# A change to a kernel

A Trainium2 kernel in raw Bass. Each change is traced through the code before it is run; then its result is given, and at the end why.

## The inputs

From the reference program:

~~~python
kernel_name = 'mk_seq_preln_d1_jaxref_r4_4c0f5b'
~~~

The reference program's inputs, by name, type and shape:

~~~text
L0_attn_x: float32 [2, 4096, 256]
L0_attn_Wq: float32 [256, 256]
L0_attn_Wk: float32 [256, 256]
L0_attn_Wv: float32 [256, 256]
L0_attn_Wo: float32 [256, 256]
L0_attn_Wf1: float32 [256, 16]
L0_attn_Wf2: float32 [16, 256]
L0_attn_Wg1: float32 [256, 16]
L0_attn_Wg2: float32 [16, 256]
L0_attn_norm_weight: float32 [256]
L0_ffn_w_q: float32 [256, 2048]
L0_ffn_bn_gamma: float32 [2048]
L0_ffn_bn_beta: float32 [2048]
L0_ffn_keys: float32 [8, 64, 2, 128]
L0_ffn_down_embed: float32 [4096, 256]
L0_ffn_up_embed: float32 [4096, 256]
~~~

## The kernel

This version passes the check below. Parts that the changes do not touch are left out, as marked.

~~~python
import concourse.bass as bass
from concourse import mybir
from contextlib import ExitStack
BATCH, SEQ, E = 2, 4096, 256
HEADS, D = 16, 16
P = 128
TOKENS = BATCH * SEQ
EG = E // P
TILE = 512
SUB = TILE // P
STEPS = SEQ // TILE
LN_EPS = 1e-5
FH, KD, TOPK, KEYS = 8, 128, 8, 64
QG = 2 * FH
QC = QG * KD
SIMS = QG * KEYS
EHI, ELO = 128, 32
CAND = 20
PAIRS = P // 2
NQ = 4
# ... lines 21 to 27 stand in the diff
SIM_STEPS = 14
ROUNDER = 1.5 * 2.0 ** 23
SMALLEST = 2.0 ** -100
SUBTILES = TOKENS // P
f32 = mybir.dt.float32
f16 = mybir.dt.float16
bf16 = mybir.dt.bfloat16
u32 = mybir.dt.uint32
ALU = mybir.AluOpType
ACT = mybir.ActivationFunctionType
AX = mybir.AxisListType
PP_STEPS = 13
# ... lines 40 to 44 left out
def inner(ap, n):
    if len(ap.shape) == 2:
        return ap.rearrange("p (a o) -> p a o", o=1).broadcast_to([ap.shape[0], ap.shape[1], n])
    return ap.rearrange("p a (b o) -> p a b o", o=1).broadcast_to([*ap.shape, n])
def pairs(eng, dst, a, b):
    eng.tensor_tensor(dst[:, :, 0:8], inner(a[:, :, 0], 8), b[:, :, 0:8], ALU.add)
    eng.tensor_tensor(dst[:, :, 8:12], inner(a[:, :, 1], 4), b[:, :, 0:4], ALU.add)
    for r in (2, 3):
        eng.tensor_tensor(dst[:, :, 8 + 2 * r:10 + 2 * r], inner(a[:, :, r], 2), b[:, :, 0:2], ALU.add)
    eng.tensor_tensor(dst[:, :, 16:20], a[:, :, 4:8], inner(b[:, :, 0], 4), ALU.add)
def attention(nc, x, wq, wk, wv, wo, wf1, wf2, wg1, wg2, norm_w, c_ident, c_sel, c_red, c_bm, down, x1_dram, x2t_dram,
# ... lines 56 to 59 left out
    with ExitStack() as ctx:
        def sb(name, shape, dt=f32):
            return ctx.enter_context(nc.sbuf_tensor(name, shape, dt))
        def ps(name, shape):
            return ctx.enter_context(nc.psum_tensor(name, shape, f32))
        def sem(name):
            return ctx.enter_context(nc.semaphore(name))
# ... lines 67 to 77 left out
        w_parts = [sb(f"w_parts{k}", [P, 2, EG, w.shape[2]], f16) for k, w in enumerate(w_all)]
# ... lines 79 to 97 left out
        xt = sb("xt", [P, 2, EG, TILE], f16)
# ... lines 99 to 121 left out
        x2t = sb("x2t", [P, SUB, 2 * EG, P], f16)
        pp = [ps(f"pp{i}", [P, TILE]) for i in range(2)]
        vb = [ps(f"vb{i}", [P, TILE]) for i in range(2)]
        o_ps = ps("o_ps", [P, TILE])
        fb = ps("fb", [P, TILE])
        pm = ps("pm", [P, EG, TILE])
# ... lines 128 to 174 left out
        def none_before(n):
            return isinstance(n, int) and n == 0
# ... lines 177 to 183 left out
        def _(sp):
# ... lines 185 to 207 left out
            def stack(n, b):
                if not (isinstance(n, int) and n < 2):
                    sp.wait_ge(s_vb, (n - 1) * UNITS)
                sp.wait_ge(s_vsplit, n + 1)
                for q in range(4):
                    for part in range(3):
                        sp.dma_start(v_s[b][part * QUAD:(part + 1) * QUAD, q],
                                     v_p[q * QUAD:(q + 1) * QUAD, part]).then_inc(s_vs, 16)
# ... lines 216 to 218 left out
            sp.dma_start(stage[:], down.rearrange("(p l) c -> p l c", l=ELO)).then_inc(s_down, 16)
# ... lines 220 to 298 left out
        def _(act):
            def evac(n, b, step, out, func, scale=1.0):
                act.wait_ge(s_ppfull, n * PP_STEPS + step + 1)
                nc.scalar.activation(out, pp[(b * PP_STEPS + step) % 2][0:out.shape[0], :], func,
# ... lines 303 to 319 left out
            def turned(n, b):
                for c in range(EG):
                    evac(n, b, c, xt[:, 0, c, :], ACT.Copy, XSCALE)
            def values(n, b):
# ... lines 324 to 326 left out
                for g in range(EG):
                    act.wait_ge(s_ppfull, n * PP_STEPS + 3 + g)
                    bank = pp[(b * PP_STEPS + 2 + g) % 2]
                    nc.scalar.activation(v_f[:, g, :], bank[:], ACT.Copy, scale=w_scl[:, 4:5])
                    nc.scalar.activation(v_p[:, 0, g, :], bank[:], ACT.Copy, scale=w_scl[:, 4:5]).then_inc(s_ppfree, 1)
                evac(n, b, 4, low[:], ACT.Copy, w_scl[0:48, 5:6])
            def second_part(n):
                for g in range(EG):
                    act.wait_ge(s_vr, n * EG + g + 1)
                    nc.scalar.activation(v_p[:, 1, g, :], v_r[:, g, :], ACT.Copy).then_inc(s_v2, 1)
# ... lines 337 to 345 left out
            def forget(n, b, g):
                if not (none_before(n) and g == 0):
                    act.wait_ge(s_scan, n * UNITS + g * D)
                nc.scalar.activation(fb[:], f_s[b][:, g, :], ACT.Copy).then_inc(s_fb, 1)
            def tail_sq(n, g):
                act.wait_ge(s_og, n * EG + g + 1)
                ts = slice(g * TILE, (g + 1) * TILE)
# ... lines 353 to 358 left out
            def tail_x2t(n):
                if not none_before(n):
                    act.wait_ge(s_x2st, n * 16)
                for c in range(EG):
                    act.wait_ge(s_x2tp, n * EG + c + 1)
                    i = nc.scalar.activation(x2t[:, :, c, :], pm[:, c, :].rearrange("p (s t) -> p s t", t=P), ACT.Copy,
# ... lines 365 to 396 left out
            for k, w in enumerate(w_all):
                nc.scalar.activation(w_parts[k][:, 0], w[:], ACT.Copy, scale=w_scl[:, k:k + 1]).then_inc(s_wh, 1)
# ... lines 399 to 417 left out
        def _(dve):
# ... lines 419 to 470 left out
            def tail_ogn(n, g):
                if g == 0:
                    dve.wait_ge(s_rms, n + 1)
                ts = slice(g * TILE, (g + 1) * TILE)
                nc.vector.tensor_tensor(og[:, ts], og[:, ts], sq[:, ts], ALU.mult).then_inc(s_ogn, 1)
            def tail_x1(n, half):
# ... lines 477 to 481 left out
                ss = slice(2 * half, 2 * half + 2)
                i = nc.vector.tensor_tensor(x1[:, ss, :].rearrange("p s e -> p (s e)"), pm[:, half, :],
                                            x_res[:, ss, :].rearrange("p s e -> p (s e)"), ALU.add)
# ... lines 485 to 580 left out
        def _(pe):
# ... lines 582 to 588 left out
            def pp_bank(n, b, step):
                if step >= 2 or not none_before(n):
                    pe.wait_ge(s_ppfree, n * PP_STEPS + step - 1)
                return pp[(b * PP_STEPS + step) % 2]
            def head(n, b, step, halves=(0, 1)):
                bank = pp_bank(n, b, step) if 0 in halves else pp[(b * PP_STEPS + step) % 2]
                if step < 2:
                    pe.wait_ge(s_xn, n + 1)
                    for s in range(SUB):
                        i = nc.tensor.transpose(bank[:, s * P:(s + 1) * P], xn[:, s, step * P:(step + 1) * P], ident[:])
                elif step < 9:
                    if step == 2 and 0 in halves:
# ... lines 601 to 603 left out
                    k = 0 if step < 4 else 1 if step == 4 else 2 if step < 7 else 3
                    g = step - (2, 4, 5, 7)[k]
                    cols = slice(0, 48) if step == 4 else slice(g * P, (g + 1) * P)
                    for c in halves:
                        for wpart, xpart in ((0, 0), (0, 1), (1, 0)):
                            i = nc.tensor.matmul(bank[0:cols.stop - cols.start, :], w_parts[k][:, wpart, c, cols],
                                                 xt[:, xpart, c, :], start=c == 0 and wpart == xpart,
                                                 stop=c == EG - 1 and wpart == 1)
                else:
                    if step == 9:
                        pe.wait_ge(s_ppfree, n * PP_STEPS + 5)
                    g = (step - 9) % EG
                    r = 0 if step < 11 else 32
# ... lines 617 to 690 left out
            for step in range(PP_STEPS):
                head(0, 0, step)
# ... lines 693 to 711 left out
def fold(nc, fw_q, gamma, beta, keys, up, c_route, cacc, stage, res):
    m_w, m_c, ones3, ident, down_t, up_s, iota, iotav, iotac, fold_f, sides, scl = res
    with ExitStack() as ctx:
        def sb(name, shape, dt=f32):
            return ctx.enter_context(nc.sbuf_tensor(name, shape, dt))
        def ps(name, shape):
            return ctx.enter_context(nc.psum_tensor(name, shape, f32))
        def sem(name):
            return ctx.enter_context(nc.semaphore(name))
        fq = sb("fq", [P, EG, QC])
        kn = sb("kn", [KEYS, FH, 2, KD])
        kt = sb("kt", [P, QG, KEYS])
        kts = sb("kts", [P, QG, KEYS])
        wt = sb("wt", [P, QG, E])
        yw = sb("yw", [P, 2, 2, E])
        gam = sb("gam", [P, QG])
        bet = sb("bet", [P, QG])
# ... lines 729 to 731 left out
        var = sb("var", [P, QG])
        mean = sb("mean", [P, QG])
        mh = sb("mh", [P, QG])
        s_bn = sb("s_bn", [P, QG])
        cst = sb("cst", [P, QG])
        cst3 = sb("cst3", [P, QG, 3])
        mf = sb("mf", [P, EG, SIMS])
        cf = sb("cf", [3, SIMS])
        cr = sb("cr", [3, SIMS])
        c1 = sb("c1", [3, SIMS], bf16)
        c2 = sb("c2", [3, SIMS], bf16)
        c3 = sb("c3", [3, SIMS], bf16)
        route = sb("route", [P, ROUTE])
# ... lines 745 to 748 left out
        bank = [ps(f"fb{i}", [P, 512]) for i in range(4)]
        ps_mx = ps("ps_mx", [P, 512])
# ... lines 751 to 773 left out
        NKEYT = QG // 8
        NWT = QG // 2
        NDT = EG * ELO // 4
        BY_ACT = NKEYT + NWT
        NUP = 4
        @block.sync
        def _(sp):
# ... lines 781 to 784 left out
            sp.dma_start(route[:], c_route).then_inc(s_ld, 16)
            sp.wait_ge(s_de, NDT)
            sp.dma_start(stage[:], up.rearrange("(p l) c -> p l c", l=ELO)).then_inc(s_up, 16)
# ... lines 788 to 794 left out
        def _(act):
            for j in range(NKEYT):
                act.wait_ge(s_pe, j + 1)
                nc.scalar.activation(kt[:, j * 8:j * 8 + 8, :].rearrange("p a b -> p (a b)"), bank[j % 2][:],
                                     ACT.Copy).then_inc(s_ea, 1)
            for j in range(NWT):
                act.wait_ge(s_pe, NKEYT + j + 1)
                nc.scalar.activation(wt[:, j * 2:j * 2 + 2, :].rearrange("p a b -> p (a b)"), bank[(NKEYT + j) % 2][:],
                                     ACT.Copy).then_inc(s_ea, 1)
            act.wait_ge(s_ds, 1)
            for j in range(NDT):
                act.wait_ge(s_de, j + 1)
                c, l4 = j % EG, j // EG
                nc.scalar.activation(down_t[:, 0, c, l4 * 4:l4 * 4 + 4, :].rearrange("p a b -> p (a b)"),
                                     bank[2 + j % 2][:], ACT.Copy, scale=scl[:, 0:1]).then_inc(s_dh, 1)
            for j in range(4):
                act.wait_ge(s_mm, j + 1)
                c, half = j % EG, j // EG
                nc.scalar.activation(mf[:, c, half * 512:(half + 1) * 512], bank[j][:], ACT.Copy).then_inc(s_mf, 1)
            act.wait_ge(s_us, 1)
            for j in range(NUP):
                if j == 1:
                    act.wait_ge(s_ms, 1)
                    nc.scalar.activation(m_w[:, 0], mf[:], ACT.Copy, scale=scl[:, 2:3]).then_inc(s_mh, 1)
                ls = slice(j * ELO // NUP, (j + 1) * ELO // NUP)
                nc.scalar.activation(up_s[:, 0, ls], stage[:, ls], ACT.Copy, scale=scl[:, 4:5]).then_inc(s_uh, 1)
        @block.tensor
        def _(pe):
            step = [0]
            def take(i):
                i.then_inc(s_pe, 1)
                step[0] += 1
            def free():
                if 2 <= step[0] < BY_ACT + 2:
                    pe.wait_ge(s_ea, step[0] - 1)
                elif step[0] >= 2:
                    pe.wait_ge(s_ev, step[0] - 1 - BY_ACT)
                return bank[step[0] % 2]
            def largest(k):
                pe.wait_ge(s_mx, k + 1)
                nc.tensor.transpose(ps_mx[0:1, 0:P], mx[:, 2:3], ident[:]).then_inc(s_mt, 1)
                pe.wait_ge(s_sc, k + 1)
                nc.tensor.matmul(ps_mx[:, 256:258], onesr[:], mx1[:, 2:4], start=True, stop=True).then_inc(s_bc, 1)
            largest(0)
            pe.wait_ge(s_ld, 16 * LOADS)
            for j in range(NKEYT):
                b = free()
                for i in range(8):
                    g = j * 8 + i
                    last = nc.tensor.transpose(b[:, i * KEYS:(i + 1) * KEYS], kn[:, g % FH, g // FH, :], ident[0:KEYS, 0:KEYS])
# ... lines 845 to 866 left out
            pe.wait_ge(s_ev, step[0] - BY_ACT)
# ... lines 868 to 882 left out
            for g in range(QG):
# ... lines 884 to 888 left out
            pe.wait_ge(s_ev, step[0] - BY_ACT)
            pe.wait_ge(s_dl, NDT)
            for j in range(4):
                c, half = j % EG, j // EG
                for i in range(8):
                    g = half * 8 + i
                    last = nc.tensor.matmul(bank[j][:, i * KEYS:(i + 1) * KEYS], wt[:, g, c * P:(c + 1) * P], kts[:, g, :],
                                            start=True, stop=True)
                last.then_inc(s_mm, 1)
            largest(1)
            for half in range(2):
                pe.wait_ge(s_mf, half + 1)
                for i in range(8):
                    g = half * 8 + i
                    last = nc.tensor.matmul(bank[half][0:3, i * KEYS:(i + 1) * KEYS], cst3[:, g, :], kt[:, g, :],
                                            start=True, stop=True)
                last.then_inc(s_mm, 1)
            largest(2)
        @block.vector
        def _(dve):
            step = [BY_ACT]
            def full():
                dve.wait_ge(s_pe, step[0] + 1)
                step[0] += 1
                return bank[(step[0] - 1) % 2]
            def magnitude(matrix):
                nc.vector.tensor_reduce(mx[:, 2:3], matrix, AX.X, ALU.max, apply_absolute_value=True).then_inc(s_mx, 1)
            def scale(k, turn):
                dve.wait_ge(s_mt, turn + 1)
# ... lines 918 to 921 left out
                nc.vector.tensor_scalar(e1[0:1, 0:1], mx1[0:1, 1:2].bitcast(u32), 0x7F800000, None, ALU.bitwise_and)
                dve.drain()
                nc.vector.tensor_scalar(mx1[0:1, 2:3].bitcast(u32), e1[0:1, 0:1], -1.0, float((2 * 127 + 13) << 23),
                                        ALU.mult, ALU.add)
                nc.vector.tensor_scalar(mx1[0:1, 3:4].bitcast(u32), e1[0:1, 0:1], float(13 << 23), None, ALU.subtract)
                dve.drain().then_inc(s_sc, 1)
                dve.wait_ge(s_bc, turn + 1)
                return nc.vector.tensor_copy(scl[:, 2 * k:2 * k + 2], ps_mx[:, 256:258])
            nc.vector.memset(onesr[:], 1.0)
            magnitude(stage[:].rearrange("p a b -> p (a b)"))
            scale(0, 0).then_inc(s_ds, 1)
            nc.vector.tensor_scalar(mcol[:], cacc[:, :, E], 1.0 / TOKENS, None, ALU.mult).then_inc(s_v, 1)
# ... lines 934 to 941 stand in the diff
            for j in range(NDT):
                dve.wait_ge(s_dh, j + 1)
                c, l4 = j % EG, j // EG
                nc.vector.scalar_tensor_tensor(down_t[:, 1, c, l4 * 4:l4 * 4 + 4, :].rearrange("p a b -> p (a b)"),
                                               bank[2 + j % 2][:], scl[:, 0:1],
                                               down_t[:, 0, c, l4 * 4:l4 * 4 + 4, :].rearrange("p a b -> p (a b)"),
                                               ALU.mult, ALU.subtract).then_inc(s_dl, 1)
            nc.vector.tensor_copy(cacc[:, 1, 0:P], full()[:, 0:P]).then_inc(s_ev, 1)
            nc.vector.tensor_copy(mrow[0:1, :], full()[0:1, 0:E]).then_inc(s_ev, 1)
            dve.drain()
            b = full()
            nc.vector.scalar_tensor_tensor(cc[:], cacc[:, :, 0:E], 1.0 / TOKENS,
# ... lines 954 to 965 left out
            nc.vector.tensor_copy(mean[:], full()[:, 0:QG]).then_inc(s_ev, 1)
# ... lines 967 to 970 left out
            nc.vector.tensor_tensor(kts[:], kt[:], inner(s_bn[:], KEYS), ALU.mult)
# ... lines 972 to 974 left out
            nc.vector.tensor_copy(cst3[:], inner(cst[:], 3))
# ... lines 976 to 986 left out
            nc.vector.tensor_scalar(cf[:], cf[:], scl[0:3, 2:3], XSCALE, ALU.mult, ALU.mult)
# ... lines 988 to 995 left out
            nc.vector.tensor_scalar(m_c[:], c1[:], ident[0:3, 0:1], None, ALU.mult)
            dve.drain()
            nc.vector.scalar_tensor_tensor(m_c[:], c2[:], ident[0:3, 1:2], m_c[:], ALU.mult, ALU.add)
            dve.drain()
            nc.vector.scalar_tensor_tensor(m_c[:], c3[:], ident[0:3, 2:3], m_c[:], ALU.mult, ALU.add)
            for j in range(NUP):
                if j == 1:
                    dve.wait_ge(s_mh, 1)
                    nc.vector.scalar_tensor_tensor(m_w[:, 1], mf[:], scl[:, 2:3], m_w[:, 0], ALU.mult, ALU.subtract)
                dve.wait_ge(s_uh, j + 1)
                ls = slice(j * ELO // NUP, (j + 1) * ELO // NUP)
                nc.vector.scalar_tensor_tensor(up_s[:, 1, ls], stage[:, ls], scl[:, 4:5], up_s[:, 0, ls],
                                               ALU.mult, ALU.subtract)
            nc.vector.tensor_scalar(scl[:, 6:7], scl[:, 1:2], 1.0 / XSCALE, None, ALU.mult)
            nc.vector.tensor_scalar(scl[:, 7:8], scl[:, 3:4], 1.0 / XSCALE, None, ALU.mult)
            nc.vector.tensor_scalar(scl[:, 8:9], scl[:, 0:1], GSCALE, None, ALU.mult)
            nc.vector.scalar_tensor_tensor(scl[:, 9:10], scl[:, 1:2], 1.0 / (GSCALE * PSCALE), scl[:, 5:6], ALU.mult, ALU.mult)
def experts(nc, x1_dram, x2t_dram, out, stage, res):
    m_w, m_c, ones3, ident, down_t, up_s, iota, iotav, iotac, fold_f, sides, scl = res
    x1_v = x1_dram.rearrange("(m p) e -> p m e", p=P)
    x2t_v = x2t_dram.rearrange("m p k t -> p m k t")
    with ExitStack() as ctx:
        def sb(name, shape, dt=f32):
            return ctx.enter_context(nc.sbuf_tensor(name, shape, dt))
        def ps(name, shape):
            return ctx.enter_context(nc.psum_tensor(name, shape, f32))
        def sem(name):
            return ctx.enter_context(nc.semaphore(name))
        xs = [sb(f"exs{i}", [P, 2, EG, P], f16) for i in range(2)]
        xt = [sb(f"ext{i}", [P, 2, EG, P], f16) for i in range(2)]
# ... lines 1026 to 1031 stand in the diff
        i8 = sb("i8", [P, QG, TOPK], u32)
        ix = sb("ix", [P, FH, TOPK])
        iy = sb("iy", [P, FH, TOPK])
        cand = sb("cand", [P, FH, CAND])
        code = sb("code", [P, FH, CAND])
        top = sb("top", [P, FH, TOPK])
        pos = sb("pos", [P, FH, TOPK], u32)
        posh = sb("posh", [P, FH, TOPK], f16)
        oh = sb("oh", [P, FH, TOPK, CAND], f16)
        ohc = sb("ohc", [P, FH, TOPK, CAND])
        ex = sb("ex", [P, FH, TOPK])
        rs = sb("rs", [P, FH])
        pf = sb("pf", [P, FH, TOPK])
        ecode = sb("ecode", [P, FH * TOPK])
# ... lines 1046 to 1068 stand in the diff
        s_oh = sem("e_oh")
        s_dec = sem("e_dec")
        s_ohc = sem("e_ohc")
        s_ec = sem("e_ec")
        s_pf = sem("e_pf")
        s_rt = sem("e_rt")
        s_rtp = sem("e_rtp")
        s_tr = sem("e_tr")
        s_rtt = sem("e_rtt")
        s_uh = sem("e_uh")
        s_oc = sem("e_oc")
        s_a = sem("e_a")
        s_g = sem("e_g")
        s_h = sem("e_h")
        s_gh = sem("e_gh")
        s_gp = sem("e_gp")
# ... lines 1085 to 1091 stand in the diff
        def later(it, i, k):
            return it + (i + k) // 2, (i + k) % 2
        def early(m):
            return isinstance(m, int) and m < 2
        def passes(eng, period):
            def body(it, first, left):
                for i in range(2):
                    period(it * 2 + i, it, i, first and i == 0, left - i)
            body(0, True, SUBTILES)
            with nc.Fori(1, SUBTILES // 2 - 2, engines=bass.OrderedEngineSet([eng.engine]), hint_back_edge=True) as it:
                body(it, False, SUBTILES)
            body(SUBTILES // 2 - 2, False, 4)
            body(SUBTILES // 2 - 1, False, 2)
        block = ctx.enter_context(nc.Block())
        @block.sync
        def _(sp):
            def load_xs(m, i):
                reach(sp, s_sim, m - 1)
                sp.dma_start(xs[i][:].rearrange("p a c t -> p (a c t)"),
                             x2t_v[:, bass.ds(m, 1), :, :].rearrange("p m k t -> p (m k t)")).then_inc(s_xs[i], 16)
            def load_xt(m, i):
                reach(sp, s_h, (m - 1) * AG)
                sp.dma_start(xt[i][:].rearrange("p a c t -> p (a c t)"),
                             x2t_v[:, bass.ds(m, 1), :, :].rearrange("p m k t -> p (m k t)")).then_inc(s_xt[i], 16)
            def load_x1(m, i):
                reach(sp, s_y, m - 1)
                sp.dma_start(x1[i][:], x1_v[:, bass.ds(m, 1), :].rearrange("p m e -> p (m e)")).then_inc(s_x1[i], 16)
            def store(m, i):
                sp.wait_ge(s_y, m + 1)
                sp.dma_start(out[bass.ts(m, P), :], y[i][:]).then_inc(s_st, 16)
            load_xs(0, 0)
            load_xs(1, 1)
            load_xt(0, 0)
# ... lines 1125 to 1127 left out
            def period(m, it, i, first, left):
                if left > 2:
                    load_xt(m + 2, i)
                if left > 4:
# ... lines 1132 to 1136 left out
            store(SUBTILES - 2, 0)
            store(SUBTILES - 1, 1)
            sp.wait_ge(s_st, 16 * SUBTILES)
        @block.gpsimd
        def _(pool):
            def decode(m):
                pool.wait_ge(s_simu, m + 1)
                nc.gpsimd.tensor_tensor(held_p[:], held_q[:], held_q[:], ALU.mult)
                nc.gpsimd.tensor_scalar(ix[:], i8[:, 0:FH, :], float(KEYS), None, ALU.mult)
                nc.gpsimd.tensor_copy(iy[:], i8[:, FH:QG, :])
# ... lines 1147 to 1149 left out
            def lookup(m, half):
                if half == 0:
                    pool.wait_ge(s_oh, m + 1)
                    reach(pool, s_ec, m)
                hs = slice(half * FH // 2, (half + 1) * FH // 2)
                nc.gpsimd.tensor_tensor(ohc[:, hs], oh[:, hs], code[:, hs].rearrange("p h (o c) -> p h o c", o=1).broadcast_to(
                    [P, FH // 2, TOPK, CAND]), ALU.mult).then_inc(s_ohc, 1)
            def routed(m):
                pool.wait_ge(s_ec, m + 1)
                pool.wait_ge(s_pf, m + 1)
                reach(pool, s_rtp, m)
                nc.gpsimd.tensor_tensor(held_p[:], held_q[:], held_q[:], ALU.mult)
                nc.gpsimd.tensor_copy(rt[:, 2], pf[:].rearrange("p h k -> p (h k)"))
                nc.gpsimd.tensor_scalar(eh[:], ecode[:], 1.0 / ELO, None, ALU.mult)
                pool.drain()
                nc.gpsimd.tensor_tensor(rt[:, 3], pf[:].rearrange("p h k -> p (h k)"), rt[:, 2], ALU.subtract)
                nc.gpsimd.tensor_scalar(eh[:], eh[:], -(ELO - 1) / (2.0 * ELO), ROUNDER, ALU.add, ALU.add)
# ... lines 1167 to 1170 left out
                nc.gpsimd.tensor_scalar(el[:], eh[:], float(ELO), None, ALU.mult)
                pool.drain()
                nc.gpsimd.tensor_tensor(rt[:, 1], ecode[:], el[:], ALU.subtract).then_inc(s_rt, 1)
            def low(m, i, j, left):
                pool.wait_ge(s_gp, m * AG + j + 1)
                if left > 1 or j < 4:
                    if j % 2:
                        pool.wait_ge(s_oc, NQ * m + j // 2 + 3)
                    else:
                        pool.wait_ge(s_uh, NQ * m + j // 2 + 3)
                ts = slice(j * 16, (j + 1) * 16)
                nc.gpsimd.tensor_tensor(gp[i][:, 1, :, ts], gh[i][:, j], gp[i][:, 0, :, ts], ALU.subtract).then_inc(s_gl, 1)
# ... lines 1183 to 1190 left out
            def period(m, it, i, first, left):
                if left > 2:
                    lookup(m + 2, 0)
                low(m, i, 0, left)
                if left > 2:
                    lookup(m + 2, 1)
                low(m, i, 1, left)
                if left > 2:
                    routed(m + 2)
                low(m, i, 2, left)
                low(m, i, 3, left)
                if left > 3:
                    decode(m + 3)
                for j in range(4, AG):
                    low(m, i, j, left)
            passes(pool, period)
        @block.scalar
        def _(act):
            def softmax_exp(m):
                act.wait_ge(s_top, m + 1)
                nc.scalar.activation(ex[:], ex[:], ACT.Exp, scale=scl[:, 7:8]).then_inc(s_exp, 1)
            def pad(m):
                act.wait_ge(s_rt, m + 1)
                reach(act, s_tr, m)
# ... lines 1215 to 1226 stand in the diff
                    reach(act, s_gl, (m - 1) * AG)
                nc.scalar.activation(gh[i][:, :, 4 * j:4 * j + 4, :].rearrange("p k l t -> p l k t"),
                                     ps_h[j % 2][:].rearrange("p l (k t) -> p l k t", t=16),
                                     ACT.Gelu_apprx_tanh, scale=scl[:, 6:7]).then_inc(s_gh, 1)
            def high(m, i, j):
                act.wait_ge(s_g, m * AG + j + 1)
                if j == 0:
# ... lines 1234 to 1247 stand in the diff
                for j in range(AG):
# ... lines 1249 to 1255 stand in the diff
                    if left > 3 and j == 5:
                        softmax_exp(m + 3)
                    if left > 2 and j == 7:
                        pad(m + 2)
            passes(act, period)
        @block.tensor
        def _(pe):
            def sims(m, it, i, lo, hi):
                if lo == hi:
# ... lines 1265 to 1287 stand in the diff
                if j == 0:
                    pe.wait_ge(s_xt[i], it * 16 + 16)
                reach(pe, s_gh, m * AG + j - 1)
                for k in range(4):
                    out_k, l = ps_h[j % 2][:, k, :], 4 * j + k
                    for c in range(EG):
                        nc.tensor.matmul(out_k, down_t[:, 0, c, l, :], xt[i][:, 0, c, :], start=c == 0, stop=False)
                        nc.tensor.matmul(out_k, down_t[:, 0, c, l, :], xt[i][:, 1, c, :], start=False, stop=False)
# ... lines 1296 to 1312 stand in the diff
                    pe.wait_ge(s_gl, m * AG + AG)
                    reach(pe, s_y, m)
                for l in range(4 * j, 4 * j + 4):
                    nc.tensor.matmul(ps_o[:, 0:E], gp[i][:, 0, l, :], up_s[:, 0, l, :], start=l == 0, stop=False)
                    nc.tensor.matmul(ps_o[:, 0:E], gp[i][:, 0, l, :], up_s[:, 1, l, :], start=False, stop=False)
                    last = nc.tensor.matmul(ps_o[:, 0:E], gp[i][:, 1, l, :], up_s[:, 0, l, :], start=False, stop=l == ELO - 1)
                if j == AG - 1:
                    last.then_inc(s_o, 1)
            sims(0, 0, 0, 0, SIM_STEPS)
# ... lines 1322 to 1328 stand in the diff
                if not early(m):
                    combine(m - 2, i, AG - 1)
# ... lines 1331 to 1337 stand in the diff
                        hidden(m + 1, *later(it, i, 1), j)
# ... lines 1339 to 1363 stand in the diff
                for h in range(FH):
                    nc.vector.max(top[:, h, :], cand[:, h, :])
                dve.drain()
                nc.vector.tensor_tensor(ex[:], top[:], inner(top[:, :, 0], TOPK), ALU.subtract).then_inc(s_top, 1)
            def places(m):
                for h in range(FH):
                    nc.vector.max_index(pos[:, h, :], top[:, h, :], cand[:, h, :])
            def marks(m):
                dve.drain()
                nc.vector.tensor_copy(posh[:], pos[:])
                dve.drain()
                reach(dve, s_ohc, 2 * m)
                nc.vector.tensor_tensor(oh[:], inner(posh[:], CAND),
                                        iotac[:].rearrange("p (o a c) -> p o a c", o=1, a=1).broadcast_to([P, FH, TOPK, CAND]),
                                        ALU.is_equal).then_inc(s_oh, 1)
            def normal(m):
# ... lines 1380 to 1384 left out
                reach(dve, s_rt, m)
                nc.vector.scalar_tensor_tensor(pf[:], ex[:], PSCALE, inner(rs[:], TOPK), ALU.mult, ALU.mult).then_inc(s_pf, 1)
            def experts_of(m):
                dve.wait_ge(s_ohc, 2 * m + 2)
                reach(dve, s_rt, m)
                nc.vector.tensor_reduce(ecode[:].rearrange("p (h k) -> p h k", k=TOPK), ohc[:], AX.X, ALU.add).then_inc(s_ec, 1)
            def whole(table):
                n = table.shape[1]
                return table[:].rearrange("p (o b d) -> p o b d", o=1, d=DUP).broadcast_to([P, CP, n // DUP, DUP])
            def along(c, row, n):
                return rtt[c][:, row].rearrange("p b (o d) -> p b o d", o=1).broadcast_to([P, CP, n // DUP, DUP])
            def split(ap):
                return ap.rearrange("p b (n d) -> p b n d", d=DUP)
            def high_hot(m, c):
                dve.wait_ge(s_rtt, NQ * m + c + 1)
# ... lines 1400 to 1414 stand in the diff
                dve.wait_ge(s_x1[i], it * 16 + 16)
# ... lines 1416 to 1424 stand in the diff
                normal(m)
                marks(m)
                if m < 2:
                    experts_of(m)
            high_hot(0, 0)
            low_hot(0, 0)
            high_hot(0, 1)
            low_hot(0, 1)
            def period(m, it, i, first, left):
                gate(m, i, 0)
# ... lines 1435 to 1456 stand in the diff
                    best(m + 3)
                if left > 1:
                    high_hot(m + 1, 0)
                gate(m, i, 5)
                if left > 3:
                    places(m + 3)
                if left > 1:
                    low_hot(m + 1, 0)
                gate(m, i, 6)
                if left > 3:
                    normal(m + 3)
                    marks(m + 3)
                if left > 1:
                    high_hot(m + 1, 1)
                gate(m, i, 7)
                if left > 1:
                    low_hot(m + 1, 1)
            passes(dve, period)
            finish(SUBTILES - 2, SUBTILES // 2 - 1, 0)
            finish(SUBTILES - 1, SUBTILES // 2 - 1, 1)
def build(nc, x, wq, wk, wv, wo, wf1, wf2, wg1, wg2, norm_w, fw_q, gamma, beta, keys, down, up,
          c_ident, c_sel, c_red, c_bm, c_route, out):
    x1_dram = nc.dram_tensor("x1_dram", (TOKENS, E), f32, kind="Internal").ap()
    x2t_dram = nc.dram_tensor("x2t_dram", (SUBTILES, P, 2 * EG, P), f16, kind="Internal").ap()
    with ExitStack() as ctx:
        cacc = ctx.enter_context(nc.sbuf_tensor("cacc", [P, EG, E + 1], f32))
        ident = ctx.enter_context(nc.sbuf_tensor("ident", [P, P], f32))
        stage = ctx.enter_context(nc.sbuf_tensor("stage", [P, ELO, E], f32))
        attention(nc, x, wq, wk, wv, wo, wf1, wf2, wg1, wg2, norm_w, c_ident, c_sel, c_red, c_bm, down, x1_dram, x2t_dram,
                  cacc, ident, stage)
        def sb(name, shape, dt=f32):
            return ctx.enter_context(nc.sbuf_tensor(name, shape, dt))
        res = (
            sb("m_w", [P, 2, EG, SIMS], f16),
            sb("m_c", [3, SIMS], bf16),
            sb("ones3", [3, P], bf16),
            ident,
# ... lines 1494 to 1500 stand in the diff
            sb("scl", [P, 10]),
        )
        fold(nc, fw_q, gamma, beta, keys, up, c_route, cacc, stage, res)
        experts(nc, x1_dram, x2t_dram, out.rearrange("b t e -> (b t) e"), stage, res)
INPUTS = ["L0_attn_x", "L0_attn_Wq", "L0_attn_Wk", "L0_attn_Wv", "L0_attn_Wo", "L0_attn_Wf1", "L0_attn_Wf2", "L0_attn_Wg1",
          "L0_attn_Wg2", "L0_attn_norm_weight", "L0_ffn_w_q", "L0_ffn_bn_gamma", "L0_ffn_bn_beta", "L0_ffn_keys",
          "L0_ffn_down_embed", "L0_ffn_up_embed"]
def constants():
    import numpy as np
    k, m = np.arange(P)[:, None, None], np.arange(P)[None, None, :]
    dv = np.arange(D)[None, :, None]
    row, i = np.arange(3 * QUAD)[:, None, None] % QUAD, np.arange(4)[None, :, None]
    sel = (row // 4 == m // D) & (row % 4 == i)
    red = (k // D == m // D) & (m % D == dv)
    bm = np.arange(P)[:, None] // D == np.arange(P)[None, :] // D
# ... lines 1516 to 1523 stand in the diff
    f = np.float32
    return {
        "c_ident": np.eye(P, dtype=f),
        "c_sel": sel.reshape(3 * QUAD, -1).astype(f),
        "c_red": red.reshape(P, -1).astype(f) * f(D ** -0.5),
        "c_bm": bm.astype(f) * f(1.0 / D),
        "c_route": route.astype(f),
    }
def kernel(**inputs):
    import numpy as np
    import concourse.bacc as bacc
    from concourse.bass_utils import run_bass_kernel_spmd
    nc = bacc.Bacc("TRN2", target_bir_lowering=False, num_devices=1)
    arrays = {f"in_{n}": np.ascontiguousarray(inputs[n]) for n in INPUTS} | constants()
    wv = arrays["in_L0_attn_Wv"].reshape(E, EG, HEADS // EG, 4, 4).transpose(0, 1, 3, 2, 4)
    arrays["in_L0_attn_Wv"] = np.ascontiguousarray(wv.reshape(E, E))
# ... lines 1540 to 1544 left out
~~~

## The check

Each version is built for the chip and then run in the instruction-level simulator with its race detector on. The run must end, and the outputs must be finite and agree with the reference within bounds. A version can fail by a data race, a semaphore race, a deadlock, NaN or inf, wrong values, a read of memory that it has not written, or a refusal by the build. The simulator fills memory that was never written with NaN and refuses most reads of bytes that still belong to an earlier tile.

## Change 1, to the kernel above

~~~diff
--- before.py
+++ after.py
@@ -21,7 +21,7 @@
 CP = PAIRS // NQ
 DUP = 16
 AG = P // 16
-ROUTE = EHI + 2 * ELO + PAIRS + 2 + CAND
+ROUTE = EHI + ELO + PAIRS + 2 + CAND
 XSCALE = 1024.0
 PSCALE = 16384.0
 GSCALE = 2.0 ** -24
@@ -934,8 +934,8 @@
             dve.wait_ge(s_ld, 16 * LOADS)
             nc.vector.memset(ones3[:], 1.0)
             nc.vector.tensor_copy(iota[:], route[:, 0:EHI])
-            nc.vector.tensor_copy(iotav[:], route[:, EHI:EHI + 2 * ELO])
-            nc.vector.tensor_copy(fold_f[:], route[:, EHI + 2 * ELO:EHI + 2 * ELO + PAIRS])
+            nc.vector.tensor_copy(iotav[:], route[:, EHI:EHI + ELO])
+            nc.vector.tensor_copy(fold_f[:], route[:, EHI + ELO:EHI + ELO + PAIRS])
             nc.vector.tensor_copy(sides[:], route[:, ROUTE - CAND - 2:ROUTE - CAND])
             nc.vector.tensor_copy(iotac[:], route[:, ROUTE - CAND:ROUTE])
             dve.drain()
@@ -1026,6 +1026,7 @@
         x1 = [sb(f"ex1{i}", [P, E]) for i in range(2)]
         y = [sb(f"ey{i}", [P, E]) for i in range(2)]
         held = sb("held", [P, 1])
+        held_i = sb("held_i", [P, 1])
         held_p = sb("held_p", [P, 1])
         held_q = sb("held_q", [P, 1])
         s8 = sb("s8", [P, QG, TOPK])
@@ -1046,23 +1047,27 @@
         eh = sb("eh", [P, FH * TOPK])
         el = sb("el", [P, FH * TOPK])
         rt = sb("rt", [P, 4, FH * TOPK], f16)
+        ss = [sb(f"ss{i}", [P, SIMS]) for i in range(2)]
+        rtf = sb("rtf", [P, 4, PAIRS], f16)
         rtp = sb("rtp", [P, 4, 2, FH * TOPK], f16)
         rtt = [sb(f"rtt{c}", [P, 4, CP, DUP], f16) for c in range(NQ)]
         uh = [sb(f"uh{c}", [P, CP, EHI], f16) for c in range(NQ)]
-        vl = [sb(f"vl{c}", [P, 2, CP, 2 * ELO], f16) for c in range(NQ)]
+        vl = [sb(f"vl{c}", [P, 2, CP, ELO], f16) for c in range(NQ)]
         gp = [sb(f"gp{i}", [P, 2, ELO, P], f16) for i in range(2)]
         gh = [stage[:].rearrange("p (i l) (b t) -> p i (l b) t", i=2, t=P)[:, i].rearrange(
             "p (k l) (b t) -> p k (l b) t", k=AG, t=16) for i in range(2)]
-        ps_s = ps("ps_s", [P, SIMS])
+        ps_s = ps("ps_s", [P, 512])
         ps_h = [ps(f"ps_h{i}", [P, 4, P]) for i in range(2)]
-        ps_a = [ps(f"ps_a{i}", [P, 2, 8, ELO]) for i in range(2)]
-        ps_t = ps("ps_t", [P, 512])
+        ps_a = [ps(f"ps_a{i}", [P, 2, 8, ELO]) for i in range(4)]
         ps_o = ps("ps_o", [P, 512])
         s_xs = [sem(f"e_xs{i}") for i in range(2)]
         s_xt = [sem(f"e_xt{i}") for i in range(2)]
         s_x1 = [sem(f"e_x1{i}") for i in range(2)]
         s_st = sem("e_st")
+        s_simh = sem("e_simh")
         s_sim = sem("e_sim")
+        s_ss = sem("e_ss")
+        s_rtf = sem("e_rtf")
         s_simu = sem("e_simu")
         s_top = sem("e_top")
         s_exp = sem("e_exp")
@@ -1085,7 +1090,7 @@
         s_gl = sem("e_gl")
         s_o = sem("e_o")
         s_y = sem("e_y")
-        SIM_AT = (0, 0, 0, 0, 0, 0, 5, 10, SIM_STEPS)
+        SIM_AT = (0, 4, 7, 7, 7, 7, 11, 14, SIM_STEPS)
         def reach(eng, sem_, n):
             if not (isinstance(n, int) and n <= 0):
                 eng.wait_ge(sem_, n)
@@ -1215,12 +1220,17 @@
                 for b in range(2):
                     last = nc.scalar.activation(rtp[:, :, b, :], rt[:], ACT.Copy, scale=sides[:, b:b + 1])
                 last.then_inc(s_rtp, 1)
+            def similar(m, i, side):
+                act.wait_ge(s_simh, 2 * m + side + 1)
+                reach(act, s_simu, m - 1)
+                nc.scalar.activation(ss[i][:, side * 512:(side + 1) * 512], ps_s[:], ACT.Copy).then_inc(s_ss, 1)
+            def folded(m):
+                act.wait_ge(s_tr, m + 1)
+                nc.scalar.activation(rtf[:].rearrange("p a b -> p (a b)"), ps_s[:, 0:4 * PAIRS], ACT.Copy).then_inc(s_rtf, 1)
             def turned(m, c):
-                if c == 0:
-                    act.wait_ge(s_tr, m + 1)
+                act.wait_ge(s_rtf, m + 1)
                 reach(act, s_oc, NQ * (m - 1) + c + 1)
-                part = ps_t[:, 0:4 * PAIRS].rearrange("p (a b) -> p a b", a=4)[:, :, c * CP:(c + 1) * CP]
-                nc.scalar.activation(rtt[c][:], inner(part, DUP), ACT.Copy).then_inc(s_rtt, 1)
+                nc.scalar.activation(rtt[c][:], inner(rtf[:, :, c * CP:(c + 1) * CP], DUP), ACT.Copy).then_inc(s_rtt, 1)
             def gelu(m, i, j):
                 act.wait_ge(s_h, m * AG + j + 1)
                 if j == 0:
@@ -1234,14 +1244,23 @@
                     reach(act, s_o, m - 1)
                 ts = slice(j * 16, (j + 1) * 16)
                 nc.scalar.activation(gp[i][:, 0, :, ts], gh[i][:, j], ACT.Copy).then_inc(s_gp, 1)
+            for side in range(2):
+                similar(0, 0, side)
             for j in range(AG):
                 gelu(0, 0, j)
+            for side in range(2):
+                similar(1, 1, side)
             softmax_exp(0)
             pad(0)
+            folded(0)
+            for side in range(2):
+                similar(2, 0, side)
             softmax_exp(1)
             turned(0, 0)
             turned(0, 1)
             turned(0, 2)
+            for side in range(2):
+                similar(3, 1, side)
             pad(1)
             softmax_exp(2)
             def period(m, it, i, first, left):
@@ -1249,7 +1268,11 @@
                     high(m, i, j)
                     if j == 1:
                         turned(m, 3)
+                    if left > 4 and j in (2, 7):
+                        similar(m + 4, i, j // 7)
                     if left > 1:
+                        if j == 3:
+                            folded(m + 1)
                         if j in (3, 5, 7):
                             turned(m + 1, j // 2 - 1)
                         gelu(m + 1, 1 - i, j)
@@ -1265,23 +1288,31 @@
                     return
                 if lo == 0:
                     pe.wait_ge(s_xs[i], it * 16 + 16)
-                    reach(pe, s_simu, m)
+                    reach(pe, s_ss, 2 * m)
+                if lo <= 7 < hi:
+                    reach(pe, s_rtf, m - 2)
+                    pe.wait_ge(s_ss, 2 * m + 1)
                 for step in range(lo, hi):
                     side, k = step // 7, step % 7
                     cols = slice(side * 512, (side + 1) * 512)
                     if k == 0:
-                        last = nc.tensor.matmul(ps_s[:, cols], ones3[:], m_c[:, cols], start=True, stop=False)
+                        last = nc.tensor.matmul(ps_s[:], ones3[:], m_c[:, cols], start=True, stop=False)
                     else:
                         c, (xpart, wpart) = (k - 1) // 3, ((0, 0), (0, 1), (1, 0))[(k - 1) % 3]
-                        last = nc.tensor.matmul(ps_s[:, cols], xs[i][:, xpart, c, :], m_w[:, wpart, c, cols], start=False,
+                        last = nc.tensor.matmul(ps_s[:], xs[i][:, xpart, c, :], m_w[:, wpart, c, cols], start=False,
                                                 stop=k == 6)
+                    if k == 6:
+                        last.then_inc(s_simh, 1)
                 if hi == SIM_STEPS:
-                    last.then_inc(s_sim, 1)
-            def turn(m):
+                    pe.drain().then_inc(s_sim, 1)
+            def turn(m, left):
                 pe.wait_ge(s_rtp, m + 1)
-                reach(pe, s_rtt, NQ * m)
+                if left > 4:
+                    pe.wait_ge(s_ss, 2 * m + 7)
+                else:
+                    pe.wait_ge(s_ss, 2 * SUBTILES)
                 for q in range(4):
-                    last = nc.tensor.matmul(ps_t[:, q * PAIRS:(q + 1) * PAIRS], rtp[:, q].rearrange("p b k -> p (b k)"), fold_f[:],
+                    last = nc.tensor.matmul(ps_s[:, q * PAIRS:(q + 1) * PAIRS], rtp[:, q].rearrange("p b k -> p (b k)"), fold_f[:],
                                             start=True, stop=True)
                 last.then_inc(s_tr, 1)
             def hidden(m, it, i, j):
@@ -1296,17 +1327,27 @@
                         last = nc.tensor.matmul(out_k, down_t[:, 1, c, l, :], xt[i][:, 0, c, :], start=False,
                                                 stop=c == EG - 1)
                 last.then_inc(s_h, 1)
+            def gate_row(j, n, b, part):
+                c, p = j // 2, j % 2 * 8 + n
+                rows = slice(b * FH * TOPK, (b + 1) * FH * TOPK)
+                return nc.tensor.matmul(ps_a[j % 4][:, b, n, :], uh[c][rows, p, :], vl[c][rows, part, p, :], start=part == 0,
+                                        stop=part == 1)
             def weights(m, j):
-                c = j // 2
                 if j % 2 == 0:
-                    pe.wait_ge(s_oc, NQ * m + c + 1)
-                reach(pe, s_g, m * AG + j - 1)
+                    pe.wait_ge(s_oc, NQ * m + j // 2 + 1)
+                reach(pe, s_g, m * AG + j - 3)
+                before = j > 0 or not (isinstance(m, int) and m == 0)
                 for n in range(8):
-                    p = (j % 2) * 8 + n
-                    to = ps_a[j % 2][:, :, n, :]
                     for part in range(2):
-                        last = nc.tensor.matmul(to, uh[c][:, p, :], vl[c][:, part, p, :].rearrange("p (b l) -> p b l", l=ELO),
-                                                start=part == 0, stop=part == 1)
+                        gate_row(j, n, 0, part)
+                        if before:
+                            last = gate_row((j - 1) % AG, n, 1, part)
+                if before:
+                    last.then_inc(s_a, 1)
+            def weights_end():
+                for n in range(8):
+                    for part in range(2):
+                        last = gate_row(AG - 1, n, 1, part)
                 last.then_inc(s_a, 1)
             def combine(m, i, j):
                 if j == 0:
@@ -1322,7 +1363,7 @@
             for j in range(AG):
                 hidden(0, 0, 0, j)
             sims(1, 0, 1, 0, SIM_STEPS)
-            turn(0)
+            turn(0, 0)
             sims(2, 1, 0, 0, SIM_STEPS)
             sims(3, 1, 1, 0, SIM_STEPS)
             def period(m, it, i, first, left):
@@ -1331,7 +1372,7 @@
                 for j in range(AG):
                     weights(m, j)
                     if left > 1 and j == 3:
-                        turn(m + 1)
+                        turn(m + 1, left)
                     if left > 4:
                         sims(m + 4, *later(it, i, 4), SIM_AT[j], SIM_AT[j + 1])
                     if left > 1:
@@ -1339,25 +1380,26 @@
                     if j and not first:
                         combine(m - 1, 1 - i, j - 1)
             passes(pe, period)
+            weights_end()
             combine(SUBTILES - 2, 0, AG - 1)
             for j in range(AG):
                 combine(SUBTILES - 1, 1, j)
         @block.vector
         def _(dve):
-            def largest(m):
-                dve.wait_ge(s_sim, m + 1)
+            def largest(m, i):
+                dve.wait_ge(s_ss, 2 * m + 2)
                 nc.vector.memset(held[:], 0.0)
                 for g in range(QG):
-                    nc.vector.max(s8[:, g, :], ps_s[:, g * KEYS:(g + 1) * KEYS])
+                    nc.vector.max(s8[:, g, :], ss[i][:, g * KEYS:(g + 1) * KEYS])
             def sums(m):
                 dve.drain()
                 pairs(nc.vector, cand, s8[:, 0:FH, :], s8[:, FH:QG, :])
-            def indices(m, lo, hi):
+            def indices(m, i, lo, hi):
                 if lo == 0:
                     reach(dve, s_dec, m)
-                    nc.vector.memset(held[:], 0.0)
+                    nc.vector.memset(held_i[:], 0.0)
                 for g in range(lo, hi):
-                    last = nc.vector.max_index(i8[:, g, :], s8[:, g, :], ps_s[:, g * KEYS:(g + 1) * KEYS])
+                    last = nc.vector.max_index(i8[:, g, :], s8[:, g, :], ss[i][:, g * KEYS:(g + 1) * KEYS])
                 if hi == QG:
                     last.then_inc(s_simu, 1)
             def best(m):
@@ -1400,15 +1442,15 @@
                 reach(dve, s_a, (m - 1) * AG + 2 * c + 2)
                 nc.vector.tensor_tensor(split(uh[c][:]), whole(iota), along(c, 0, EHI), ALU.is_equal).then_inc(s_uh, 1)
             def low_hot(m, c):
-                nc.vector.tensor_tensor(split(vl[c][:, 1]), whole(iotav), along(c, 1, 2 * ELO), ALU.is_equal)
-                dve.drain()
-                nc.vector.tensor_tensor(split(vl[c][:, 0]), split(vl[c][:, 1]), along(c, 2, 2 * ELO), ALU.mult)
-                nc.vector.tensor_tensor(split(vl[c][:, 1]), split(vl[c][:, 1]), along(c, 3, 2 * ELO), ALU.mult).then_inc(s_oc, 1)
+                nc.vector.tensor_tensor(split(vl[c][:, 1]), whole(iotav), along(c, 1, ELO), ALU.is_equal)
+                dve.drain()
+                nc.vector.tensor_tensor(split(vl[c][:, 0]), split(vl[c][:, 1]), along(c, 2, ELO), ALU.mult)
+                nc.vector.tensor_tensor(split(vl[c][:, 1]), split(vl[c][:, 1]), along(c, 3, ELO), ALU.mult).then_inc(s_oc, 1)
             def gate(m, i, j):
                 dve.wait_ge(s_a, m * AG + j + 1)
                 if j == 0:
                     dve.wait_ge(s_gh, m * AG + AG)
-                nc.vector.scalar_tensor_tensor(gh[i][:, j], ps_a[j % 2][:].rearrange("p b n l -> p l (b n)"), scl[:, 8:9],
+                nc.vector.scalar_tensor_tensor(gh[i][:, j], ps_a[j % 4][:].rearrange("p b n l -> p l (b n)"), scl[:, 8:9],
                                                gh[i][:, j], ALU.mult, ALU.mult).then_inc(s_g, 1)
             def finish(m, it, i):
                 dve.wait_ge(s_o, m + 1)
@@ -1416,9 +1458,9 @@
                 reach(dve, s_st, m * 16)
                 nc.vector.scalar_tensor_tensor(y[i][:], ps_o[:, 0:E], scl[:, 9:10], x1[i][:], ALU.mult, ALU.add).then_inc(s_y, 1)
             for m in range(3):
-                largest(m)
+                largest(m, m % 2)
                 sums(m)
-                indices(m, 0, QG)
+                indices(m, m % 2, 0, QG)
                 dve.drain()
                 best(m)
                 places(m)
@@ -1435,22 +1477,22 @@
                 if not early(m):
                     finish(m - 2, *later(it, i, -2))
                 if left > 3:
-                    largest(m + 3)
+                    largest(m + 3, 1 - i)
                 high_hot(m, 2)
                 gate(m, i, 1)
                 if left > 3:
                     sums(m + 3)
-                    indices(m + 3, 0, 8)
+                    indices(m + 3, 1 - i, 0, 8)
                 low_hot(m, 2)
                 gate(m, i, 2)
                 if left > 2:
                     experts_of(m + 2)
                 if left > 3:
-                    indices(m + 3, 8, 11)
+                    indices(m + 3, 1 - i, 8, 11)
                 high_hot(m, 3)
                 gate(m, i, 3)
                 if left > 3:
-                    indices(m + 3, 11, QG)
+                    indices(m + 3, 1 - i, 11, QG)
                 low_hot(m, 3)
                 gate(m, i, 4)
                 if left > 3:
@@ -1494,7 +1536,7 @@
             sb("down_t", [P, 2, EG, ELO, EHI], f16),
             sb("up_s", [P, 2, ELO, E], f16),
             sb("iota", [P, EHI], f16),
-            sb("iotav", [P, 2 * ELO], f16),
+            sb("iotav", [P, ELO], f16),
             sb("iotac", [P, CAND], f16),
             sb("fold_f", [P, PAIRS], f16),
             sb("sides", [P, 2]),
@@ -1516,8 +1558,8 @@
     tok, second = np.arange(P), np.arange(P) % 16 // 8
     route = np.zeros((P, ROUTE))
     route[:, 0:EHI] = np.arange(EHI)
-    route[:, EHI:EHI + 2 * ELO] = np.arange(2 * ELO) - ELO * (tok[:, None] >= FH * TOPK)
-    route[:, EHI + 2 * ELO:EHI + 2 * ELO + PAIRS] = (tok // 16 * 8 + tok % 8)[:, None] == np.arange(PAIRS)
+    route[:, EHI:EHI + ELO] = np.arange(ELO)
+    route[:, EHI + ELO:EHI + ELO + PAIRS] = (tok // 16 * 8 + tok % 8)[:, None] == np.arange(PAIRS)
     route[:, ROUTE - CAND - 2] = second == 0
     route[:, ROUTE - CAND - 1] = second == 1
     route[:, ROUTE - CAND:] = np.arange(CAND)
~~~

### Trace

1. The diff, hunk by hunk.
- `ROUTE` drops from `EHI + 2 * ELO + ...` to `EHI + ELO + ...`, and `fold` copies `iotav` and `fold_f` from the new columns.
- `experts` buffers: `held_i`, `ss[0..1]` ([P, 1024] f32) and `rtf` are added, and `vl` narrows to `ELO` columns.
- PSUM: `ps_s` becomes [P, 512], `ps_a` has four tiles, and `ps_t` is gone.
- Semaphores `s_simh`, `s_ss`, `s_rtf` are new, and `SIM_AT` has new values.
- ACT: `similar` and `folded` are new, `turned` reads `rtf`, and the prologue and period call them.
- PE: `sims` works in halves through one bank. `turn(m, left)` writes `ps_s`. `gate_row`, `weights` and `weights_end` use half-row operands.
- PE calls: `turn(0, 0)`, `turn(m + 1, left)`, `weights_end()`.
- DVE: `largest` and `indices` read `ss`, `low_hot` is narrower, and `gate` reads `ps_a[j % 4]`.
- `res` narrows `iotav`, and `constants` lays out `route` anew.

2. Route layout. ROUTE = 128 + 32 + 64 + 2 + 20 = 246. The host fills 0:128, 128:160 and 160:224, then columns 224, 225 and 226:246. `fold` reads `iotav` at 128:160, `fold_f` at 160:224 and `sides` at 224:226. All match, and `iotav` [P, 32] fits `whole(iotav)` with 32 // 16 = 2 groups. Closed.

3. Space. SBUF per partition: `ss` adds 2 × 4096 = 8192 bytes. Each `vl` falls from 2·16·64·2 = 4096 to 2048, which saves 8192 over four. `rtf` adds 4·64·2 = 512, and `held_i` is one column. Growth is small. PSUM before: 2 + 2 + 2 + 1 + 1 = 8 banks. After: `ps_s` 1, `ps_h` 2, `ps_a` 4 (2·8·32·4 = 2048 bytes each), `ps_o` 1, which is 8. It fits.

4. PE prologue. The first call is `sims(0, 0, 0, 0, SIM_STEPS)`, with lo = 0 and hi = 14. Its lines in order:
- `pe.wait_ge(s_xs[i], it * 16 + 16)` needs 16, met by `load_xs(0, 0)`, whose `reach(sp, s_sim, -1)` emits nothing.
- `reach(pe, s_ss, 2 * m)` with n = 0 emits nothing.
- `if lo <= 7 < hi:` is 0 <= 7 < 14, true. `reach(pe, s_rtf, m - 2)` with n = -2 emits nothing. `pe.wait_ge(s_ss, 2 * m + 1)` is emitted as s_ss >= 1.
- Only then does `for step in range(lo, hi):` start.

Question: can `s_ss` be 1 before step 0 is issued? It is incremented only in `similar`: `nc.scalar.activation(ss[i]..., ps_s[:], ACT.Copy).then_inc(s_ss, 1)`. The first such call, `similar(0, 0, 0)`, begins with `act.wait_ge(s_simh, 1)`. `s_simh` is incremented only by `if k == 6: last.then_inc(s_simh, 1)`, first at step 6 inside the loop behind the PE wait. The wait meant for step 7 stands before step 0 when one call covers all fourteen steps. PE waits on ACT and ACT on PE, both at zero. No other engine increments either semaphore. This is a cycle.

5. The steady calls, for contrast. In a period `SIM_AT` gives (0,4), (4,7), (7,7) three times, (7,11), (11,14) and (14,14). The call (4,7) does not satisfy 7 < hi, while (7,11) does, with side 0 finished three groups earlier. For `sims(m + 4)` the wait is s_ss >= 2m + 9, which is `similar(m + 4, i, 0)` at ACT j = 2. `s_rtf` >= m + 2 is `folded(m + 1)` at j = 3. The split form is consistent. Only the whole form of the prologue (m = 0, 1, 2, 3) closes on itself.

6. `turn(0, 0)`, as if step 4 were absent. The signature is `turn(m, left)`, so left = 0 and the else branch emits `pe.wait_ge(s_ss, 2 * SUBTILES)`. SUBTILES = 8192 // 128 = 64, so the wait is s_ss >= 128. At this point PE has issued only `sims` 0 and 1, which yield at most 4 copies. `sims(2, ...)` stands after `turn(0, 0)` on the same queue. A second independent cycle follows. Inside the period the branch is reached with left <= 4, where the last `sims` has been issued, so 128 is reachable there.

7. `s_a` counting. `weights(0, 0)` has `before` False and increments nothing. `weights(0, 1)` gives 1 when group 0 has both halves, and `weights(m, j)` gives 8m + j. `gate(m, i, j)` waits for 8m + j + 1, so it runs after `weights(m, j + 1)`, and `weights_end` supplies 512 for the final gate. `reach(pe, s_g, m * AG + j - 3)` covers the bank's previous user j - 4. For `low_hot(m, 2)` the gates 0 and 1 need `weights(m, 2)`, issued before `weights(m, 4)` needs s_oc 4m + 3. These waits add no further cycle.

8. Row tiles. `uh[c][rows, p, :]` and `vl[c][rows, part, p, :]` both start at partition 0 or 64, which are legal starts. Inside one `weights` call the two row halves go to banks j % 4 and (j - 1) % 4, which differ. The Trainium skill's PSUM page warns that two row tiles may not write one bank at the same time. Between calls of `weights`, full-height matmuls of `hidden` or `combine` usually stand. In the last period (left = 1) none stands between j = 0 and j = 1: the half-0 write of bank 0, n = 7, is followed by one half-1 and one half-0 matmul and then by the half-1 write of bank 0. A collision there is conceivable, but it lies at the end of the kernel, behind steps 4 and 6.

9. Accumulation flags. `start=part == 0` clears bits over the whole bank, but the matching `part == 1` to that bank follows with no other start in it, since the interleaved matmul uses the other bank. Completed sums keep their data. Closed.

10. ACT and DVE reads. `largest(0, 0)` waits s_ss >= 2, and `similar` guards reuse of `ss[i]` with s_simu >= m - 1, the release of subtile m - 2. `folded(0)` waits s_tr >= 1, and `turned` waits `s_rtf`. Every new buffer has a writer before its reader, so no uninitialised read precedes the hang.

11. Weighing. `attention` and `fold` run before this block and change only in route columns, which agree. The first PE matmul group in `experts` is blocked by s_ss >= 1, certain on every schedule; `turn(0, 0)` would block next, also certain. The possible row-tile collision comes much later. The forecast is a deadlock between tensor and scalar at the start of `experts`, before any output is stored.

Verdict before the run: it deadlocks (chance of passing: 2 in 100).

### Result

The version deadlocked.

~~~text
DeadlockException: Deadlock detected!
simulate(): machine quiescent with 62 timeline(s) still parked — deadlock:
  core 0 I-12003: parked on SemWait { wait: SyncWait { sync_type: semaphore, id: 174, ant_name: Some("e_ss"), wait_mode: sem_ge_imm, wait_value: Some(2), wait_reg: None }, receive_overhead_ns: 7 }
  core 0 I-5930: parked on SemWait { wait: SyncWait { sync_type: semaphore, id: 173, ant_name: Some("e_sim"), wait_mode: sem_ge_imm, wait_value: Some(1), wait_reg: None }, receive_overhead_ns: 0 }
[cut]
~~~

## Trying a fix

Steps 4 and 6 hold. The cut message shows `e_ss` >= 2, awaited by `largest(0, 0)`, and `e_sim` >= 1, likely the left-out `load_xs(2, 0)`. Step 7 needs its waits there; `turn(0)` needs count 4; `sims(2)` must also await `folded(0)`, or it overwrites `ps_s`.

~~~diff
--- before.py
+++ after.py
@@ -1290,8 +1290,8 @@
                     pe.wait_ge(s_xs[i], it * 16 + 16)
                     reach(pe, s_ss, 2 * m)
-                if lo <= 7 < hi:
-                    reach(pe, s_rtf, m - 2)
-                    pe.wait_ge(s_ss, 2 * m + 1)
                 for step in range(lo, hi):
+                    if step == 7:
+                        reach(pe, s_rtf, m - 2)
+                        pe.wait_ge(s_ss, 2 * m + 1)
                     side, k = step // 7, step % 7
                     cols = slice(side * 512, (side + 1) * 512)
@@ -1306,10 +1306,7 @@
                 if hi == SIM_STEPS:
                     pe.drain().then_inc(s_sim, 1)
-            def turn(m, left):
+            def turn(m, copied):
                 pe.wait_ge(s_rtp, m + 1)
-                if left > 4:
-                    pe.wait_ge(s_ss, 2 * m + 7)
-                else:
-                    pe.wait_ge(s_ss, 2 * SUBTILES)
+                pe.wait_ge(s_ss, copied)
                 for q in range(4):
                     last = nc.tensor.matmul(ps_s[:, q * PAIRS:(q + 1) * PAIRS], rtp[:, q].rearrange("p b k -> p (b k)"), fold_f[:],
@@ -1364,5 +1361,6 @@
                 hidden(0, 0, 0, j)
             sims(1, 0, 1, 0, SIM_STEPS)
-            turn(0, 0)
+            turn(0, 4)
+            pe.wait_ge(s_rtf, 1)
             sims(2, 1, 0, 0, SIM_STEPS)
             sims(3, 1, 1, 0, SIM_STEPS)
@@ -1373,5 +1371,5 @@
                     weights(m, j)
                     if left > 1 and j == 3:
-                        turn(m + 1, left)
+                        turn(m + 1, 2 * m + 9 if left > 4 else 2 * SUBTILES)
                     if left > 4:
                         sims(m + 4, *later(it, i, 4), SIM_AT[j], SIM_AT[j + 1])
~~~

Side 0 now reaches `s_simh` before PE waits for its copy. Four copies precede `folded(0)` on ACT, and `s_rtf` >= 1 needs nothing from `sims(2)`, so the prologue closes without a cycle. Period counts stay 2m + 9 and 128, and no memory is added. The remaining risks are left-out prologue lines, ordering that rests on ACT's queue, and the row-tile writes of step 8. A pass is likely. Chance of passing: 84 in 100.

The patched version failed with a data race.

~~~text
PsumBankConflict: PSUM bank conflict (core 0): PE WRITE(ps_a0) and the earlier PE WRITE(ps_a0) both use PSUM bank 3, partitions 0-31, and nothing orders them: the earlier instruction is PE instruction #2809 and engine PE is only synchronized with PE instructions through #2793. PSUM collision: two Tensor Engine matmuls from different row tiles (stationary operands at SBUF partitions 0 and 64, tiling mode 64x128) write the same PSUM bank quadrant (partitions 0-127 and 0-127) without ordering. The PE array runs different row tiles of one tiling mode concurrently; on trn2 this is NRT error 1004 (PSUM_COLLISION) at 4 or more fp32 columns per matmul and silently wrong sums at 1-2 columns. Order the two with a semaphore wait, or put them on different banks. (neuron-cc's scheduler fences such pairs, in a pass concourse does not run; Tile serializes the accesses to each PSUM bank.)
[cut]
~~~

### A second try, on top of the first

The first try's deadlock is gone, and a fault that it hid now shows. The cut message reports two PE writes of `ps_a0`, from row tiles at partitions 0 and 64. `weights(m, j)` writes the lower half into bank `j % 4`. The next call adds the upper half there through `gate_row((j - 1) % AG, n, 1, part)`. Before the gate nothing orders the pair. The gap from #2793 to #2809 is 16, the number of matmuls in `weights(0, 0)`, whose last is likely #2809. So the full-height matmuls in between, on which step 8 relied, do not count as ordering. The change's half-row form set this off. The upper half needs a wait for the lower half's completion, in `weights` and in `weights_end`. The opposite order is covered by `s_a`, then `s_g`.

~~~diff
--- before.py
+++ after.py
@@ -1084,4 +1084,5 @@
         s_oc = sem("e_oc")
         s_a = sem("e_a")
+        s_ah = sem("e_ah")
         s_g = sem("e_g")
         s_h = sem("e_h")
@@ -1335,7 +1336,11 @@
                 reach(pe, s_g, m * AG + j - 3)
                 before = j > 0 or not (isinstance(m, int) and m == 0)
+                if before:
+                    pe.wait_ge(s_ah, m * AG + j)
                 for n in range(8):
                     for part in range(2):
-                        gate_row(j, n, 0, part)
+                        lower = gate_row(j, n, 0, part)
+                        if n == 7 and part == 1:
+                            lower.then_inc(s_ah, 1)
                         if before:
                             last = gate_row((j - 1) % AG, n, 1, part)
@@ -1343,4 +1348,5 @@
                     last.then_inc(s_a, 1)
             def weights_end():
+                pe.wait_ge(s_ah, SUBTILES * AG)
                 for n in range(8):
                     for part in range(2):
~~~

Each `weights` call adds one to `s_ah` on its last lower-half matmul, so `weights(m, j)` finds m * AG + j there, and `weights_end` finds 512. Each wait names only earlier PE work, hence no cycle. Interleaved halves use different banks, and bank reuse follows the gate. One more semaphore is taken. A further hidden race or a numerical fault in the late periods remains possible, but the printed counts agree. Chance of passing: 83 in 100.

The patched version passed the check.

The run confirms that the patched version passes; it was not run on a chip. The patch cures the faults. The wait on `s_ah` also holds back one lower-half matmul per call, which did not need it; what it must rule out is the overlap of the two halves of one bank. The deadlock that the second try calls the first try's was that of change 1, which the first try removed. `pe.wait_ge(s_rtf, 1)` was never tested alone, so it is not proven. `load_xs(2, 0)` was a guess at left-out lines, marked likely.

## Why change 1 failed

A wait may not precede, on its own queue, the instruction that leads to its increment; the code gives this rule. Before the change both halves of `sims` had their own columns of `ps_s`, and `turn` wrote `ps_t`, so no wait on a copy stood between them. A chip would hang too, since its engines wait on the same semaphores.

The second rule is for row tiles. The Trainium skill's page on PSUM says that different row tiles may not write one bank at the same time, and that software must order them. Queue order alone does not. Before the change each matmul in `weights` spanned all 128 rows, so no two row tiles met in `ps_a`. The half-row operands took that protection away.

The trace in hindsight. The forecast was right, and step 4 decided it. Step 5 says side 0 was "finished three groups earlier"; it ends at j = 1 and step 7 comes at j = 5, four groups later.

Step 6 holds from the code, but no run reached that wait in its unpatched form. The trace missed one hazard (not run): `sims(2, ...)` after `turn(0, 0)` overwrites `ps_s` with no wait for `folded(0)`, since `reach(pe, s_rtf, m - 2)` is empty at m = 2. The patched version adds `pe.wait_ge(s_rtf, 1)`.

Step 8 had the right hazard but took full-height matmuls between the calls for order and looked only at the last period. The first try's run reported the pair, likely already between `weights(0, 0)` and `weights(0, 1)`. So "comes much later" in step 11 is likely false as well. The patched version orders the halves by `s_ah`.

To carry over. When work is split into halves through one bank, run every call that covers both halves at once and check that the mid-way wait stands after the first half. Then compare each literal count in a prologue wait with what has been issued before it on that queue. Where two row tiles of one tiling mode write one bank quadrant, look for a semaphore wait or an explicit drain between them, and do not count other matmuls in between as order.
